# Pacing the indirect gathers of source rows on the GpSimd queue in the first layer of the quick path

A Trainium2 kernel in raw Bass, reviewed for correctness before it was run.

## The reference

~~~python
import numpy as np
import jax
import jax.numpy as jnp
def _softmax(x, axis=-1):
    return jax.nn.softmax(x, axis=axis)
def _gelu(x):
    return jax.nn.gelu(x, approximate=True)
def _silu(x):
    return jax.nn.silu(x)
def _sigmoid(x):
    return jax.nn.sigmoid(x)
def _layernorm(x, axis=-1, eps=1e-05):
    m = jnp.mean(x, axis=axis, keepdims=True)
    v = jnp.var(x, axis=axis, keepdims=True)
    return (x - m) / jnp.sqrt(v + eps)
def _scatter_add(tgt, idx, src, axis=0):
    return tgt.at[idx].add(src)
def _segment_sum(src, seg, n):
    return jax.ops.segment_sum(src, seg, n)
kernel_name = 'mk_gnn_resnorm_d2_gnn_r8_443f5c'
def setup_inputs(seed: int=0):
    np.random.seed(seed)
    _w = jnp.asarray
    def _rec_inputs():
        import jax
        import jax.numpy as jnp
        _gk = jax.random.key(seed)
        x = -0.000202 + 1 * jax.random.normal(jax.random.fold_in(_gk, 1), (12500, 128), jnp.float32)
        src = jax.random.randint(jax.random.fold_in(_gk, 2), (200000,), 0, 12500, jnp.int32)
        dst = jax.random.randint(jax.random.fold_in(_gk, 3), (200000,), 0, 12500, jnp.int32)
        _o = jnp.argsort(dst, stable=True)
        src = src[_o]
        dst = dst[_o]
        edge_attr_16 = 0.000254156 + 0.999948 * jax.random.normal(jax.random.fold_in(_gk, 11), (200000, 16), jnp.float32)
        edge_type_9 = jax.random.randint(jax.random.fold_in(_gk, 13), (200000,), 0, 9, jnp.int32)
        return (x, src, dst, edge_attr_16, edge_type_9)
    x, src, dst, edge_attr_16, edge_type_9 = _rec_inputs()
    def _L0_gnn_setup():
        import jax, jax.numpy as jnp
        import numpy as np
        NUM_EDGE_TYPES = 8
        HIDDEN = 128
        N_NODES = 6250
        N_EDGES = 75000
        def _gru_cell(x, h, W_ih, W_hh, b_ih, b_hh):
            H = h.shape[-1]
            gi = x @ W_ih.T + b_ih
            gh = h @ W_hh.T + b_hh
            i_r, i_z, i_n = (gi[:, :H], gi[:, H:2 * H], gi[:, 2 * H:])
            h_r, h_z, h_n = (gh[:, :H], gh[:, H:2 * H], gh[:, 2 * H:])
            r = jax.nn.sigmoid(i_r + h_r)
            z = jax.nn.sigmoid(i_z + h_z)
            n = jnp.tanh(i_n + r * h_n)
            return (1.0 - z) * n + z * h
        key = jax.random.key(seed)
        ks = jax.random.split(key, 10)
        H = HIDDEN
        h = jax.random.normal(ks[0], (N_NODES, H), dtype=jnp.float32)
        edge_index = jax.random.randint(ks[1], (2, N_EDGES), 0, N_NODES, dtype=jnp.int32)
        edge_type = jax.random.randint(ks[2], (N_EDGES,), 0, NUM_EDGE_TYPES + 1, dtype=jnp.int32)
        s = 1.0 / np.sqrt(H)
        W_msg = jax.random.uniform(ks[3], (H, H), jnp.float32, -s, s)
        b_msg = jax.random.uniform(ks[4], (H,), jnp.float32, -s, s)
        edge_embed = jax.random.normal(ks[5], (NUM_EDGE_TYPES + 1, H), dtype=jnp.float32)
        W_ih = jax.random.uniform(ks[6], (3 * H, H), jnp.float32, -s, s)
        W_hh = jax.random.uniform(ks[7], (3 * H, H), jnp.float32, -s, s)
        b_ih = jax.random.uniform(ks[8], (3 * H,), jnp.float32, -s, s)
        b_hh = jax.random.uniform(ks[9], (3 * H,), jnp.float32, -s, s)
        return {'h': h, 'edge_index': edge_index, 'edge_type': edge_type, 'num_nodes': N_NODES, 'W_msg': W_msg, 'b_msg': b_msg, 'edge_embed': edge_embed, 'W_ih': W_ih, 'W_hh': W_hh, 'b_ih': b_ih, 'b_hh': b_hh}
    _L0_gnn_all = _L0_gnn_setup()
    _L0_gnn_in = {k: v for k, v in _L0_gnn_all.items() if k in ('W_msg', 'b_msg', 'edge_embed', 'W_ih', 'W_hh', 'b_ih', 'b_hh')}
    del _L0_gnn_all
    def _L1_gnn_setup():
        import jax, jax.numpy as jnp
        import numpy as np
        N, E, H, DE = (6250, 100000, 128, 16)
        BN_EPS = 1e-05
        def _bn_eval(h, g, b, rm, rv):
            return g * (h - rm) * jax.lax.rsqrt(rv + BN_EPS) + b
        def _gin_layer(x, ei, ea, p, concat):
            enc_w, enc_b, w1, b1, g, be, rm, rv, w2, b2 = p
            ee = ea @ enc_w + enc_b
            src = x[ei[1]]
            h = jnp.concatenate([src, ee], axis=1) if concat else src + ee
            agg = jax.ops.segment_sum(h, ei[0], num_segments=x.shape[0])
            h = agg @ w1 + b1
            h = jax.nn.relu(_bn_eval(h, g, be, rm, rv))
            return h @ w2 + b2
        key = jax.random.key(seed)
        ks = jax.random.split(key, 32)
        d = {'x': jax.random.normal(ks[0], (N, H), jnp.float32), 'edge_index': jax.random.randint(ks[1], (2, E), 0, N, jnp.int64 if jax.config.jax_enable_x64 else jnp.int32), 'edge_attr': jax.random.normal(ks[2], (E, DE), jnp.float32), 'self_loop_index': 0, 'self_loop_type': 1, 'enc_w0': jax.random.normal(ks[3], (DE, H), jnp.float32) * 0.1, 'enc_b0': jax.random.normal(ks[4], (H,), jnp.float32) * 0.1, 'w1_0': jax.random.normal(ks[5], (H, 2 * H), jnp.float32) * 0.05, 'b1_0': jax.random.normal(ks[6], (2 * H,), jnp.float32) * 0.05, 'g0': jax.random.normal(ks[7], (2 * H,), jnp.float32), 'be0': jax.random.normal(ks[8], (2 * H,), jnp.float32) * 0.1, 'rm0': jax.random.normal(ks[9], (2 * H,), jnp.float32) * 0.1, 'rv0': jax.random.uniform(ks[10], (2 * H,), jnp.float32, 0.5, 1.5), 'w2_0': jax.random.normal(ks[11], (2 * H, H), jnp.float32) * 0.05, 'b2_0': jax.random.normal(ks[12], (H,), jnp.float32) * 0.05, 'enc_w': jax.random.normal(ks[13], (2, DE, H), jnp.float32) * 0.1, 'enc_b': jax.random.normal(ks[14], (2, H), jnp.float32) * 0.1, 'w1': jax.random.normal(ks[15], (2, 2 * H, 2 * H), jnp.float32) * 0.05, 'b1': jax.random.normal(ks[16], (2, 2 * H), jnp.float32) * 0.05, 'g': jax.random.normal(ks[17], (2, 2 * H), jnp.float32), 'be': jax.random.normal(ks[18], (2, 2 * H), jnp.float32) * 0.1, 'rm': jax.random.normal(ks[19], (2, 2 * H), jnp.float32) * 0.1, 'rv': jax.random.uniform(ks[20], (2, 2 * H), jnp.float32, 0.5, 1.5), 'w2': jax.random.normal(ks[21], (2, 2 * H, H), jnp.float32) * 0.05, 'b2': jax.random.normal(ks[22], (2, H), jnp.float32) * 0.05}
        return d
    _L1_gnn_all = _L1_gnn_setup()
    _L1_gnn_in = {k: v for k, v in _L1_gnn_all.items() if k in ('enc_w0', 'enc_b0', 'w1_0', 'b1_0', 'g0', 'be0', 'rm0', 'rv0', 'w2_0', 'b2_0', 'enc_w', 'enc_b', 'w1', 'b1', 'g', 'be', 'rm', 'rv', 'w2', 'b2')}
    del _L1_gnn_all
    return {'x': x, 'src': src, 'dst': dst, 'edge_attr_16': edge_attr_16, 'edge_type_9': edge_type_9, 'L0_gnn_W_msg': _L0_gnn_in['W_msg'], 'L0_gnn_b_msg': _L0_gnn_in['b_msg'], 'L0_gnn_edge_embed': _L0_gnn_in['edge_embed'], 'L0_gnn_W_ih': _L0_gnn_in['W_ih'], 'L0_gnn_W_hh': _L0_gnn_in['W_hh'], 'L0_gnn_b_ih': _L0_gnn_in['b_ih'], 'L0_gnn_b_hh': _L0_gnn_in['b_hh'], 'L1_gnn_enc_w0': _L1_gnn_in['enc_w0'], 'L1_gnn_enc_b0': _L1_gnn_in['enc_b0'], 'L1_gnn_w1_0': _L1_gnn_in['w1_0'], 'L1_gnn_b1_0': _L1_gnn_in['b1_0'], 'L1_gnn_g0': _L1_gnn_in['g0'], 'L1_gnn_be0': _L1_gnn_in['be0'], 'L1_gnn_rm0': _L1_gnn_in['rm0'], 'L1_gnn_rv0': _L1_gnn_in['rv0'], 'L1_gnn_w2_0': _L1_gnn_in['w2_0'], 'L1_gnn_b2_0': _L1_gnn_in['b2_0'], 'L1_gnn_enc_w': _L1_gnn_in['enc_w'], 'L1_gnn_enc_b': _L1_gnn_in['enc_b'], 'L1_gnn_w1': _L1_gnn_in['w1'], 'L1_gnn_b1': _L1_gnn_in['b1'], 'L1_gnn_g': _L1_gnn_in['g'], 'L1_gnn_be': _L1_gnn_in['be'], 'L1_gnn_rm': _L1_gnn_in['rm'], 'L1_gnn_rv': _L1_gnn_in['rv'], 'L1_gnn_w2': _L1_gnn_in['w2'], 'L1_gnn_b2': _L1_gnn_in['b2']}
def reference(x, src, dst, edge_attr_16, edge_type_9, L0_gnn_W_msg, L0_gnn_b_msg, L0_gnn_edge_embed, L0_gnn_W_ih, L0_gnn_W_hh, L0_gnn_b_ih, L0_gnn_b_hh, L1_gnn_enc_w0, L1_gnn_enc_b0, L1_gnn_w1_0, L1_gnn_b1_0, L1_gnn_g0, L1_gnn_be0, L1_gnn_rm0, L1_gnn_rv0, L1_gnn_w2_0, L1_gnn_b2_0, L1_gnn_enc_w, L1_gnn_enc_b, L1_gnn_w1, L1_gnn_b1, L1_gnn_g, L1_gnn_be, L1_gnn_rm, L1_gnn_rv, L1_gnn_w2, L1_gnn_b2):
    import jax
    import jax.numpy as jnp
    def _L0_gnn_ref(h, edge_index, edge_type, num_nodes, W_msg, b_msg, edge_embed, W_ih, W_hh, b_ih, b_hh):
        import jax, jax.numpy as jnp
        import numpy as np
        NUM_EDGE_TYPES = 8
        HIDDEN = 128
        N_NODES = 6250
        N_EDGES = 75000
        def _gru_cell(x, h, W_ih, W_hh, b_ih, b_hh):
            H = h.shape[-1]
            gi = x @ W_ih.T + b_ih
            gh = h @ W_hh.T + b_hh
            i_r, i_z, i_n = (gi[:, :H], gi[:, H:2 * H], gi[:, 2 * H:])
            h_r, h_z, h_n = (gh[:, :H], gh[:, H:2 * H], gh[:, 2 * H:])
            r = jax.nn.sigmoid(i_r + h_r)
            z = jax.nn.sigmoid(i_z + h_z)
            n = jnp.tanh(i_n + r * h_n)
            return (1.0 - z) * n + z * h
        src = edge_index[0]
        dst = edge_index[1]
        src_h = h[src] @ W_msg.T + b_msg
        emb = edge_embed[jnp.clip(edge_type, 0, NUM_EDGE_TYPES)]
        msg = src_h + emb
        messages = jax.ops.segment_sum(msg, dst, num_segments=num_nodes)
        h_new = _gru_cell(messages, h[:num_nodes], W_ih, W_hh, b_ih, b_hh)
        result = jnp.zeros_like(h).at[:num_nodes].set(h_new)
        return result
    def _L1_gnn_ref(x, edge_index, edge_attr, self_loop_index, self_loop_type, enc_w0, enc_b0, w1_0, b1_0, g0, be0, rm0, rv0, w2_0, b2_0, enc_w, enc_b, w1, b1, g, be, rm, rv, w2, b2):
        import jax, jax.numpy as jnp
        import numpy as np
        N, E, H, DE = (6250, 100000, 128, 16)
        BN_EPS = 1e-05
        def _bn_eval(h, g, b, rm, rv):
            return g * (h - rm) * jax.lax.rsqrt(rv + BN_EPS) + b
        def _gin_layer(x, ei, ea, p, concat):
            enc_w, enc_b, w1, b1, g, be, rm, rv, w2, b2 = p
            ee = ea @ enc_w + enc_b
            src = x[ei[1]]
            h = jnp.concatenate([src, ee], axis=1) if concat else src + ee
            agg = jax.ops.segment_sum(h, ei[0], num_segments=x.shape[0])
            h = agg @ w1 + b1
            h = jax.nn.relu(_bn_eval(h, g, be, rm, rv))
            return h @ w2 + b2
        n = x.shape[0]
        loops = jnp.arange(n, dtype=edge_index.dtype)
        ei = jnp.concatenate([edge_index, jnp.stack([loops, loops])], axis=1)
        sl_attr = jnp.zeros((n, edge_attr.shape[1]), edge_attr.dtype)
        sl_attr = sl_attr.at[:, self_loop_index].set(jnp.asarray(self_loop_type, edge_attr.dtype))
        ea = jnp.concatenate([edge_attr, sl_attr], axis=0)
        p0 = (enc_w0, enc_b0, w1_0, b1_0, g0, be0, rm0, rv0, w2_0, b2_0)
        h = jax.nn.relu(_gin_layer(x, ei, ea, p0, concat=False))
        for i in range(2):
            pi = tuple((a[i] for a in (enc_w, enc_b, w1, b1, g, be, rm, rv, w2, b2)))
            h = _gin_layer(h, ei, ea, pi, concat=True)
            if i < 1:
                h = jax.nn.relu(h)
        return h
    edge_index = jnp.stack([src, dst])
    x = _layernorm(x + _L0_gnn_ref(x, edge_index, edge_type_9, 12500, L0_gnn_W_msg, L0_gnn_b_msg, L0_gnn_edge_embed, L0_gnn_W_ih, L0_gnn_W_hh, L0_gnn_b_ih, L0_gnn_b_hh), axis=-1)
    x = _layernorm(x + _L1_gnn_ref(x, edge_index, edge_attr_16, 0, 1, L1_gnn_enc_w0, L1_gnn_enc_b0, L1_gnn_w1_0, L1_gnn_b1_0, L1_gnn_g0, L1_gnn_be0, L1_gnn_rm0, L1_gnn_rv0, L1_gnn_w2_0, L1_gnn_b2_0, L1_gnn_enc_w, L1_gnn_enc_b, L1_gnn_w1, L1_gnn_b1, L1_gnn_g, L1_gnn_be, L1_gnn_rm, L1_gnn_rv, L1_gnn_w2, L1_gnn_b2), axis=-1)
    return x
_drawn_inputs = setup_inputs
def setup_inputs(seed=0):
    import zlib
    import numpy as np
    out = dict(_drawn_inputs(seed))
    spreads = {}
    factors = {'L0_gnn_W_msg': 3.723,
     'L0_gnn_W_hh': 7.959,
     'L0_gnn_b_ih': 7.31,
     'L0_gnn_b_hh': 33.428,
     'L1_gnn_enc_w0': 3.347,
     'L1_gnn_b1_0': 6.456,
     'L1_gnn_be0': 3.437,
     'L1_gnn_rm0': 3.897,
     'L1_gnn_b2_0': 3.073,
     'L1_gnn_b1': 8.0,
     'L1_gnn_be': 8.0,
     'L1_gnn_rm': 7.074,
     'L1_gnn_b2': 8.0}
    for name, (base, spread) in spreads.items():
        noise = np.random.default_rng([zlib.crc32(name.encode()), seed]).standard_normal(out[name].shape)
        drawn = base * np.exp(spread * noise) if base else spread * noise
        out[name] = jnp.asarray(drawn.astype(out[name].dtype))
    for name, factor in factors.items():
        out[name] = (out[name] * factor).astype(out[name].dtype)
    return out
~~~

## The kernel before

This version passed the check below.

Parts that the change does not touch are left out, as marked.

~~~python
import concourse.bass as bass
from concourse import mybir
from concourse.alu_op_type import AluOpType as ALU
from contextlib import ExitStack
F32 = mybir.dt.float32
BF16 = mybir.dt.bfloat16
F16 = mybir.dt.float16
F32R = mybir.dt.float32r
U16 = mybir.dt.uint16
U8 = mybir.dt.uint8
I32 = mybir.dt.int32
ACT = mybir.ActivationFunctionType
X = mybir.AxisListType.X
P = 128
N = 12500
NB = 98
NP = NB * P
NX = NP + P
E = 200000
C = 1563
RW = 20
SKEW = 41
EPS = 1e-5
PADS = 0
GT = 4
GB = 7
NGR = NB // GB
J = 15
ND = NB * J
JX = J
XD = 4 * JX
QS0 = 16 * JX - 2
K = 7
TS = [(K + 1) // 2, K // 2]
TO = [0, TS[0]]
LT = TS[0]
LR = 6
NS = NB * K
TRASH = ND + NS
CP = 1564
NTQ = TRASH + CP
SG = 25
BD = 4 * J
HALF = 2 * J
MR = 5
RM = 6
AH = 4
HB = [0, 16, 32, BD - 4, BD]
NQ0 = (C + GT - 1) // GT
QL = 2 * NB
LEAD = 4
ROW_AT = [13 * i // 8 for i in range(8)]
XC = 3 * P + 51
QR = 16
TC = 56
XW = 400
OFF_ROW = 8
IX = 49
DR = 4
NT = C + NB
NTP = 1664
NTF = 1624
W0 = 64
NBIN = NB + 1
W5 = 5
NG5 = 313
CH = 8
CW = CH * W5
NCH = (NG5 + CH - 1) // CH
RC = 64
NRC = NTP // RC
NK = (NP + 511) // 512
# ... lines 73 to 97 left out
WIN = windows()
NG = WIN[-1].g0 + WIN[-1].groups
HEAD = WIN[1].hi
CUTS = {0: [16, 36], 1: [36]}
# ... lines 102 to 113 left out
PIECES = pieces()
# ... lines 115 to 117 left out
NULLS_FIRST = 4
LAG = 3
PACE = 54
CLAG = 4
HU = 13
# ... lines 123 to 130 left out
CARRY = carries()
# ... lines 132 to 151 left out
UNITS = units()
TURNED = [x for x in UNITS if x.turn is not None]
CELLS = [(m, i) for m, x in enumerate(UNITS) for i in range(x.n)]
# ... lines 155 to 160 left out
NEA = (JX + 1) // 2 * 6
CUT_U = [0, 5, 9, HU, 17, 21, SG]
# ... lines 163 to 173 left out
BATCH = [Batch(6 * p + i, p, a, b) for p in range((JX + 1) // 2) for i, (a, b) in enumerate(zip(CUT_U, CUT_U[1:]))]
# ... lines 175 to 195 left out
UNIT_AT, UNIT_REST = beside()
XAT = {6 + 2 * i: i for i in range(SG)}
# ... lines 198 to 215 left out
NGRP, NODE = [], []
# ... lines 217 to 219 left out
PLACE = {4 * x.u + i: x.n0 + i for x in NGRP for i in range(x.nb)}
# ... lines 221 to 235 left out
SLOTS = first_schedule()
INDEX_AT = [range(NS // IX * k // len(SLOTS), NS // IX * (k + 1) // len(SLOTS)) for k in range(len(SLOTS))]
COUNTED = {s[0]: i for i, s in enumerate(SLOTS) if s[1]}
GATHERED = {s[0]: i for i, s in enumerate(SLOTS) if s[1] is False}
def summed_beside(r):
    return max(2 * r - 2, GATHERED[QS0 + r - QR] + 1 if r >= QR else 0)
def rows_summed(n):
    return sum(1 if x.dense else 2 for x, _ in NODE[:n + 1])
def stored(g):
    return 16 * (g // 2 + 1)
def tiles_of(q, tiles):
    return min(GT, tiles - GT * q)
def rows_value(q, ring):
    return sum(16 * tiles_of(p + QS0, C) for p in range(q % ring, q + 1, ring))
ORDER = list(range(J, SG)) + list(range(J))
# ... lines 251 to 260 left out
GRP = [Group(k) for k in range(3 * SG)]
# ... lines 262 to 265 left out
ENC = 7
FIRST = Steps({15: 0, 27: 1, 37: 2}, 4, 5, (9, 10), 15, 20, 21, 22, 23, 10, 13)
LATER = Steps({9: 0, 21: 1, 31: 2}, 0, None, (6, 7), 12, 17, 18, 19, 20, 9, 12)
# ... lines 269 to 274 left out
WIDE = [0]
# ... lines 276 to 288 left out
def first_rows(i):
    return sum(16 * tiles_of(q + QS0, C) for q in range(i, NQ0 - QS0, QR))
def rows_out(f):
    return 16 * sum(1 + (ORDER[g] == SG - 1) for g in range(f % 2, f + 1, 2))
# ... lines 293 to 313 left out
class Agg:
# ... lines 315 to 323 left out
    def n(self, q):
        return min(GT, self.tiles - GT * q)
    def rows_value(self, q):
        return 16 * (GT * (q // 4) + self.n(q))
    def hot_value(self, q):
# ... lines 329 to 333 left out
def general(nc, ctx, kept, used, gathers, x, dst, src, typ, ea, wmsgT, wihT, whhT, emb, bmsg, bih, bhh, encT, w1a, w1b, w2, pv, out):
    WM, WI, WH, EC, W1A, W1B, W2, MM, EB, PV, SCL, IOTA, DIF, TRI, IDN, ONE, V17, EP, ZER, FL, FW = kept.tensors
    PS = kept.banks
    spare = [Later(s) for s in used]
    def sb(name, shape, dt=F32):
        return ctx.enter_context(nc.sbuf_tensor(name, shape, dt))
    def new(name):
        return Later(gathers.pop())
    def sem(name):
        return spare.pop() if spare else Later(Sem(ctx.enter_context(nc.semaphore(name))))
    RBd = nc.dram_tensor("rec_b", (P * NTP, 3), F32).ap()
    RAd = nc.dram_tensor("rec_a", (P * NTP, RW), F32).ap()
    X1d = nc.dram_tensor("x1_rows", (NP, P), F32).ap()
    H1d = nc.dram_tensor("h1_rows", (NP, P), F32).ap()
    H2d = nc.dram_tensor("h2_rows", (NP, P), F32).ap()
    BIG = sb("BIG", [P, 2 * NX])
    XR = sb("XR", [P, 6800])
    DR = sb("DR", [P, 8192])
    SRCi = sb("SRCi", [P, C], I32)[:, :]
    BT = BIG[64:97, NX + 9600:NX + 9600 + NTP].bitcast(I32)
    G = sb("G", [P, 4, GT, P])
    S_ = sb("S", [P, 4, GT, P])
    BR = BIG[64:65, NX + 8000:NX + 9536].rearrange("p (a n) -> p a n", a=3)
    IDB = sb("IDB", [P, P], BF16)
    ONB = sb("ONB", [P, 1], BF16)
    CNT = sb("CNT", [P, 2, NBIN])
    BASE = sb("BASE", [P, 2, NBIN])
    SM = sb("SM", [P, 4, 100])
    SMI = sb("SMI", [P, 2, 100], I32)
    SC = sb("SC", [P, 4, 4])
    SCI = sb("SCI", [P, 2, 4], I32)
    TEND = sb("TEND", [1, 2, NB])
    tables_ready = []
    AGG = BIG[:, 0:NX]
# ... lines 368 to 378 left out
    TYPF = dq(1564)
    dq(144)
    HI = dq(788).bitcast(BF16)
    TMPI = DR[:, 4060:4060 + C].bitcast(I32)
    JUNK = [DR[:, 4060 + 788 * i:4060 + 788 * (i + 1)].bitcast(BF16) for i in range(2)]
    GE = DR[:, 4060:4060 + NTP // 2].bitcast(BF16)
    IOTT = DR[:, 6368:6368 + NTP]
    dw = carve(DR[:, 4060:])
    OH = [dw(248).bitcast(BF16)[:, 0:W5 * NBIN].rearrange("p (c b) -> p c b", b=NBIN) for _ in range(4)]
    PRD = [dw(W5 * NBIN).rearrange("p (c b) -> p c b", b=NBIN) for _ in range(2)]
    RNK = [dw(CW) for _ in range(2)]
    RKI = [dw(3 * CW).bitcast(I32).rearrange("p (a c) -> p a c", a=3) for _ in range(2)]
    hi_ = carve(BIG[:, NX:2 * NX])
    RECB = hi_(3 * C).rearrange("p (c w) -> p c w", w=3)
    POSB = hi_(C).bitcast(I32)
    xr = carve(XR)
    POSA = xr(C).bitcast(I32)
    DSTi = xr(C).bitcast(I32)
    RELS = xr(782).bitcast(BF16)
    EAR = [xr(CW * 16).rearrange("p (c w) -> p c w", w=16) for _ in range(2)]
    RECA = [xr(CW * RW).rearrange("p (c w) -> p c w", w=RW) for _ in range(2)]
    NULA = XR[:, 3908:3908 + 52 * RW].rearrange("p (c w) -> p c w", w=RW)
    NULB = XR[:, 5188:5188 + 416 * 3].rearrange("p (c w) -> p c w", w=3)
# ... lines 402 to 404 left out
    RAR = [xr2(RC * RW).rearrange("p (c w) -> p c w", w=RW) for _ in range(3)]
    IDXA = xr2(NTP).bitcast(I32)
    RELA = xr2(NTP // 2).bitcast(BF16)
# ... lines 408 to 410 left out
    OT = [dr0(GT * 9).rearrange("p (c w) -> p c w", w=9) for _ in range(4)]
    dr = carve(DR)
    XB = [dr(P) for _ in range(4)]
    XMT = [dr(2 * P) for _ in range(2)]
    RZ = [dr(2 * P) for _ in range(2)]
    TN = [dr(P) for _ in range(2)]
    DD = [dr(2 * P) for _ in range(2)]
    ST = [dr(GB * 8).rearrange("p (c w) -> p c w", w=8) for _ in range(2)]
    dy = carve(DR[:, 6368:])
    Y = [dy(GB * P).rearrange("p (c w) -> p c w", w=P) for _ in range(2)]
    dr2 = carve(DR)
    HID = [dr2(1024).rearrange("p (c w) -> p c w", w=512) for _ in range(2)]
    TRS = [dr2(512).rearrange("p (c w) -> p c w", w=P) for _ in range(2)]
    XO = [dr2(512).rearrange("p (c w) -> p c w", w=P) for _ in range(2)]
    ST2 = [dr2(32).rearrange("p (c w) -> p c w", w=8) for _ in range(2)]
    OUTS = [dr2(512) for _ in range(2)]
# ... lines 427 to 488 left out
    SETUP_ZER, SETUP_NULB, SETUP_NULA, SETUP_C = 4, 6, 8, 11
# ... lines 490 to 498 left out
    def sort_vector(v, S, st):
# ... lines 500 to 555 left out
        R = PS[4][:, 0:W5 * NBIN].rearrange("p (c b) -> p c b", b=NBIN)
# ... lines 557 to 589 left out
    def sort_tensor(t, S):
# ... lines 591 to 606 left out
        R = PS[4][:, 0:W5 * NBIN].rearrange("p (c b) -> p c b", b=NBIN)
# ... lines 608 to 671 left out
    def agg_tensor(t, A, after):
        width = A.width
        for q in range(A.groups):
            n, sl, b = A.n(q), q % 4, q % 2
            t.wait_ge(A.got[sl].sem, A.got[sl].base + A.rows_value(q))
            t.wait_ge(A.hot.sem, A.hot.base + A.hot_value(q))
            if q >= 2:
# ... lines 679 to 708 left out
    def part1_vector(v):
        st = Count(step1)
        q0_set()
        A = aggs[0]
# ... lines 713 to 851 left out
    def part2_vector(v):
        st = Count(step2)
        for lay in range(3):
            layer_set(lay)
            A = aggs[1 + lay]
# ... lines 857 to 963 left out
    def part2_scalar(s):
        for lay in range(3):
            layer_set(lay)
            A = aggs[1 + lay]
# ... lines 968 to 1002 left out
    def part1_tensor(t):
        q0_set()
        A = aggs[0]
# ... lines 1006 to 1063 left out
    def part2_tensor(t):
        for lay in range(3):
            layer_set(lay)
            A = aggs[1 + lay]
# ... lines 1068 to 1097 left out
    def part1_gpsimd(g):
        q0_set()
        A = aggs[0]
# ... lines 1101 to 1149 left out
    def part1_sync(y):
        q0_set()
        A = aggs[0]
# ... lines 1153 to 1188 left out
    def part2_sync(y):
        for lay in range(3):
            layer_set(lay)
            A = aggs[1 + lay]
# ... lines 1193 to 1253 left out
def program(nc, x, dst, src, typ, ea, wmsgT, wihT, whhT, emb, bmsg, bih, bhh, encT, w1a, w1b, w2, pv, out):
    ctx = ExitStack()
    with ctx:
        def sb(name, shape, dt=F32, into=ctx):
            return into.enter_context(nc.sbuf_tensor(name, shape, dt))
        made_sems = []
        def sem(name):
            made_sems.append(Sem(ctx.enter_context(nc.semaphore(name))))
            return made_sems[-1]
        RAd = nc.dram_tensor("rec_q", (P * NTQ, RW), F32).ap()
        Md = nc.dram_tensor("counts", (SG * P, J * 1024), BF16).ap()
        HDd = [nc.dram_tensor(f"h{i}_dense", (P * BD, 2 * P), F32).ap() for i in range(3)]
        HGd = [nc.dram_tensor(f"h{i}_gathered", (NP - P * BD, 3 * P), BF16).ap() for i in range(3)]
        HTd = [nc.dram_tensor(f"h{i}_cols", (P, NP), F32).ap() for i in range(3)]
        XPd = nc.dram_tensor("x_parts", (NX, 3 * P), BF16).ap()
        X1d = nc.dram_tensor("x1_q", (NP, P), F32).ap()
        ADd = nc.dram_tensor("x_sums", (P, 512 * JX), F32).ap()
        TPd = nc.dram_tensor("attr_parts", (34, NP), F32).ap()
# ... lines 1272 to 1276 left out
        WM = sb("WM", [P, P])
        WI = sb("WI", [P, 384])
        WH = sb("WH", [P, 384])
        EC = sb("EC", [P, 51])
# ... lines 1281 to 1283 left out
        MMA = sb("MM", [P, 3, 256])
        MM = MMA[0:17, :, :]
        EB = sb("EB", [96, 2, P])
        PV = sb("PV", [P, 33])
        SCL = sb("SCL", [P, 3, 4])
        IOTA = sb("IOTA", [P, P])
        DIF = sb("DIF", [P, P])
        TRI = sb("TRI", [P, P])
        IDN = sb("IDN", [P, P])
        ONE = sb("ONE", [P, P])
        V17 = sb("V17", [17, 4])
        EP = sb("EP", [P, 1])
        ZER = sb("ZER", [P, 1])
        FL = sb("FL", [1, 8], I32)
        FW = sb("FW", [P, 8])
        NCNT = sb("NCNT", [P, NB])
        IOTH = sb("IOTH", [P, P], F16)
        PS = [ctx.enter_context(nc.psum_tensor(f"ps{i}", [P, 512], F32)) for i in range(8)]
        quick = ExitStack()
        IDXA = sb("IDXA", [P, NS], I32, quick)
        RELA = sb("RELA", [P, NS], F32, quick)
        ECT = sb("ECT", [17, P], F32, quick)
        MMR = sb("MMR", [98, 2, 256], F32R, quick)
        ACS = sb("ACS", [P, NB, 17], F32, quick)
# ... lines 1308 to 1311 left out
        DREL = sb("DREL", [P, C], F32, front)
        TYPF = sb("TYPF", [P, C], F16, front)
        WMI = sb("WMI", [P, 384], F32, front)
        EBI = sb("EBI", [16, 512], F32, front)
        PADX = sb("PADX", [P, 3 * P], BF16, front)
        EBT = sb("EBT", [P, 16], F32, front)
        WMT = sb("WMT", [P, P], F32, front)
        IO256 = sb("IO256", [P, 256], F16, front)
        XMT = sb("XMT", [P, 2, 2 * P], F32, front)
        RZ = sb("RZ", [P, 2, 2 * P], F32, front)
        DD = sb("DD", [P, 2, 2 * P], F32, front)
        Y = sb("Y", [P, 2, 4, P], F32, front)
        PCW = sb("PC", [P, 2, 1024], F32, front)
        PC = PCW[:, :, 0:768].bitcast(BF16).rearrange("p q (b a f) -> p q b a f", b=4, a=3)
        PCR = PCW[:, :, :].bitcast(F32R).rearrange("p q (b a f) -> p q b a f", b=4, a=2)
        TY0 = sb("TY0", [P, 4, 9], F32, front)
        TAS = PCW[:, :, 768:836].rearrange("p q (c k) -> p q c k", k=17)
        RT = sb("RT", [P, 4, P], F32, front)
        XT = sb("XT", [P, 2, 512], F32, front)
        MT = sb("MT", [P, 3, 1024], BF16, front)
        MTB = sb("MTB", [P, 2, 2048], BF16, front)
        XPS = sb("XPS", [P, 3, 4, 3, P], BF16, front)
        IOTM = sb("IOTM", [P, 7, NB // 7 + 2], F16, front)
        I258 = sb("I258", [P, 3, 88], F16, front)
        BRR = Y[0:1, 0, :, :].rearrange("p a b -> p (a b)")
        front.close()
        recx0 = XPS[:, :, :, :, :].rearrange("p q b a f -> p (q b a f)").bitcast(F32)
        RECX = [recx0[:, IX * RW * i:IX * RW * (i + 1)].rearrange("p (c w) -> p c w", w=RW) for i in range(2)]
        ECR = XMT[:, :, :].rearrange("p a b -> p (a b)")[:, 0:196].rearrange("p (i n) -> p i n", i=2)
        BRI = DD[0:1, :, :].rearrange("p a b -> p (a b)")[:, 0:512]
        BRH = RZ[0:1, :, :].rearrange("p a b -> p (a b)")[:, 0:512]
# ... lines 1343 to 1352 left out
        DJ = big(CP // 2).bitcast(F16)
        RELS = big(CP // 2).bitcast(F16)
        POSF = big(CP)
        POSI = big(C).bitcast(I32)
        MK = [big(80) for _ in range(2)]
        KEY = [big(80) for _ in range(2)]
        RNK = [big(80) for _ in range(2)]
        TW = [big(80) for _ in range(3)]
        RI = [big(80).bitcast(I32) for _ in range(3)]
        OH = [big(GT * NB // 2).bitcast(F16).rearrange("p (c b) -> p c b", b=NB) for _ in range(3)]
        PRD = [big(GT * NB).rearrange("p (c b) -> p c b", b=NB) for _ in range(2)]
        EAR = [big(64 * 16).rearrange("p (c w) -> p c w", w=16) for _ in range(2)]
        RECA = [big(64 * RW).rearrange("p (c w) -> p c w", w=RW) for _ in range(3)]
        recs0 = big(2 * 2 * 4 * HU * RW)
        RECS = [recs0[:, 8 * HU * RW * i:8 * HU * RW * (i + 1)].rearrange("p (j c w) -> p j c w", j=2, w=RW) for i in range(2)]
        DSI = [big(8 * HU).bitcast(I32).rearrange("p (j c) -> p j c", j=2) for _ in range(2)]
        DSK = [big(8 * HU).rearrange("p (j c) -> p j c", j=2) for _ in range(2)]
        DSW = [big(8 * HU).rearrange("p (j c) -> p j c", j=2) for _ in range(2)]
        EAS = [big(2 * 20 * 51 // 2).bitcast(BF16).rearrange("p (j c a k) -> p j c a k", j=2, a=3, k=17) for _ in range(2)]
        OHS = [big(GT * 66).bitcast(BF16).rearrange("p (c b) -> p c b", b=132) for _ in range(3)]
        OHD = [big(129).bitcast(BF16) for _ in range(8)]
        MST = [mst0[:, 512 * i:512 * (i + 1)].bitcast(BF16).rearrange("p (k c) -> p k c", c=P) for i in range(4)]
        CAR = big(NB).bitcast(F16).rearrange("p (a b) -> p a b", a=2)
        SELH = big(64).bitcast(F16)
        I132 = big(69).bitcast(F16).rearrange("p (a b) -> p a b", a=3)
        TRIH = big(64).bitcast(F16)
        ONEH = big(64).bitcast(F16)
        TMPI = recs0[:, 0:C].bitcast(I32)
        TYPi = recs0[:, 1960:1960 + C].bitcast(I32)
        N0B = mst0[:, 0:1600]
        NULA = mst0[:, 1600:1600 + 49 * RW].rearrange("p (c w) -> p c w", w=RW)
        ring = carve(BIG2)
        XG = ring(QR * GT * XW // 2).bitcast(BF16).rearrange("p (q i w) -> p q i w", q=QR, i=GT)
        SX = ring(QR * GT * 128).bitcast(BF16).rearrange("p (q i w) -> p q i w", q=QR, i=GT)
        SXD = ring(DR * GT * 128).bitcast(BF16).rearrange("p (q i w) -> p q i w", q=DR, i=GT)
        OTD = ring(DR * GT * 8).bitcast(BF16).rearrange("p (q i w) -> p q i w", q=DR, i=GT)
        ADB = ring(1024).rearrange("p (a c) -> p a c", a=2)
        SUMR = ring(288).rearrange("p (a c) -> p a c", a=2)
        T10 = ring(256)[0:16, :].rearrange("p (a c) -> p a c", a=2)
        ST = ring(64).rearrange("p (a b c) -> p a b c", a=2, b=4)
        XB = ring(512).rearrange("p (a c) -> p a c", a=4)
        layers = ExitStack()
        HP = sb("HP", [P, BD, 2, P], F32R, layers)
        MS = sb("MS", [P, MR, 1024], BF16, layers)
        MSR = sb("MSR", [P, RM, 2, 512], F32R, layers)
        GL = sb("GL", [P, LR, LT, 448], BF16, layers)
        SL = sb("SL", [P, LR, LT, P], BF16, layers)
        HTI = sb("HTI", [P, 2, 512], F32, layers)
        AGS = sb("AGS", [P, 512], F32, layers)
        HID = sb("HID", [P, 2, 512], F32, layers)
        HTO = sb("HTO", [P, 2, 512], F32, layers)
        T17 = sb("T17", [17, 2, 512], F32, layers)
        TP = sb("TP", [17, 2, 2, 512], F32R, layers)
        TL = sb("TL", [98, 2, 512], F32R, layers)
        PLW = sb("PCL", [P, 2, 1024], F32, layers)
        PCL = PLW[:, :, 0:768].bitcast(BF16).rearrange("p q (b a f) -> p q b a f", b=4, a=3)
        PLR = PLW[:, :, :].bitcast(F32R).rearrange("p q (b a f) -> p q b a f", b=4, a=2)
        RL = sb("RL", [P, 4, P], F32, layers)
        STL = sb("STL", [P, 2, 4, 8], F32, layers)
        REA = sb("REA", [P, 4 * K * (2 * RW + 51)], F32, layers)
        RECL = REA[:, 0:8 * K * RW].rearrange("p (a c w) -> p a c w", a=2, w=RW)
        EAP = REA[:, 8 * K * RW:4 * K * (2 * RW + 51)].bitcast(BF16).rearrange("p (a c r k) -> p a c r k", a=2, r=3, k=17)
        ER = sb("ER", [P, 4 * K, 17], F32, layers)
        CNT = sb("CNTQ", [17, SG + 1], F32, layers)
        ROW = MMA[:, :, :].rearrange("p a b -> p (a b)")[:, 0:2 * (P + 17)].rearrange("p (a b) -> p a b", a=2)
        MSB = MS[:, :, :].bitcast(U8)
        layers.close()
        XO = REA[:, 0:1024].rearrange("p (a c f) -> p a c f", a=2, c=4)
        YL = REA[:, 1024:2048].rearrange("p (a c f) -> p a c f", a=2, c=4)
# ... lines 1422 to 1447 left out
        idx_made = sem("idx_made")
        rows_in = [sem(f"rows_in{i}") for i in range(QR)]
        q0_hot = sem("q0_onehots")
        q0_sum = sem("q0_sums")
# ... lines 1452 to 1527 left out
        CONST_NULA, CONST_ALL = 3, 13
# ... lines 1529 to 1850 left out
        def slot_onehots(v, k):
# ... lines 1852 to 1856 left out
            elif dense is not None:
                r = q - QS0
                if r >= QR:
                    v.wait_ge(q0_sum.sem, GATHERED[q - QR] + 1)
                first_onehots(v, q, SX[:, r % QR, :, :], XG[:, r % QR, :, 3 * P:3 * P + 9])
        def first_vector(v):
            for i in range(4):
# ... lines 1864 to 2423 left out
        def first_gathered(t, q):
            n, r, k, at = tiles_of(q, C), (q - QS0) % QR, (q + 2) // 4, (q + 2) % 4
            t.wait_ge(rows_in[r].sem, rows_value(q - QS0, QR))
            t.wait_ge(q0_hot.sem, 2 * (GATHERED[q] + 1))
            if at == 0 and k - 3 >= XD:
# ... lines 2429 to 2470 left out
                    f = before - SG
                    t.wait_ge(tp_in[f % 2].sem, 32 * (f // 2 + 1))
                if before:
                    t.wait_ge(hid_act.sem, 2 * before)
                t.wait_ge(agg_done.sem, before + 1)
                for i in range(2):
                    cols = slice(P * i, P * (i + 1))
                    got = t.matmul(PS[4 + i][:, 0:wb], W1A[:, lb, cols], AGS[:, 0:wb], start=True, stop=lb == 0)
                    if lb:
                        got = t.matmul(PS[4 + i][:, 0:wb], MMR[:, lb - 1, cols], TL[:, before % 2, 0:wb], start=False, stop=True)
                    got.then_inc(*hid_mm.inc())
            if step == 1:
                t.wait_ge(hid_act.sem, 2 * before + 2)
                if before:
                    free_rows(t, before - 1)
                if before == SG + 3:
                    t.wait_ge(flags.sem, 3)
                t.matmul(PS[6][:, 0:wb], W2[:, lb, 0, :], HID[:, 0, 0:wb], start=True, stop=False)
                t.matmul(PS[6][:, 0:wb], W2[:, lb, 1, :], HID[:, 1, 0:wb], start=False, stop=True).then_inc(*out_mm.inc())
            if step == 2:
                t.wait_ge(out_act.sem, before + 1)
                for i in range(nb):
                    got = t.transpose(PS[6][:, P * i:P * (i + 1)], HTO[:, before % 2, P * i:P * (i + 1)], IDN[:])
                got.then_inc(*tr_mm.inc())
        def encoded_tensor(t, before):
            t.wait_ge(t17_done.sem, 2 * before + 1)
            t.matmul(PS[before % 2][:, 0:GRP[before].w], ECT[:], T17[:, before % 2, 0:GRP[before].w], start=False, stop=True,
                     skip_group_check=True).then_inc(*enc_mm.inc())
        def rows_tensor(t, x, g):
            r, c, at = x.group0 + g, g // 2, g % 2
            n, w = x.block0 + c, XC if x.lay == 0 else 3 * P
            bank = PS[3 + 4 * (n % 2)]
            t.wait_ge(rows_in[r % LR].sem, layer_rows(r))
            t.wait_ge(row_hot.sem, r + 1)
            if x.lay == 0:
                t.wait_ge(row_attr.sem, r + 1)
            if at == 0 and n >= 2:
                t.wait_ge(row_red.sem, n - 1)
            for i in range(TS[at]):
                got = t.matmul(bank[:, 0:w], SL[:, r % LR, i, :], GL[:, r % LR, i, 0:w], start=at + i == 0,
                               stop=at == 1 and i == TS[1] - 1, skip_group_check=True)
            got.then_inc(*row_sum.inc())
        def widened(e, g):
            if on_vector(g):
                e.wait_ge(wide_dve.sem, WIDE[g + 1])
            else:
                e.wait_ge(mtb.sem, len(CELLS) // 2 + g + 1 - WIDE[g + 1])
        def layer_tensor(t, k):
            if k == 3 * SG:
                for step in range(3):
                    mlp_tensor(t, step, k - 1)
                return
            x = GRP[k]
            lay, w = x.lay, x.w
            bank = PS[k % 2]
            first = 1 <= k <= SG
            mlp_at = steps_of(k).mlp
            if k >= 2:
                t.wait_ge(agg_done.sem, k - 1)
            for d in range(BD):
                g = HALF * k + d // 2
                if d % 2 == 0:
                    widened(t, g)
                if k % SG == 0 and d in HB:
                    t.wait_ge(hp_in[HB.index(d)].sem, 16 * (lay + 1))
                for part in range(2):
                    got = t.matmul(bank[:, 0:w], HP[:, d, part, :], MSR[:, g % RM, d % 2, 0:w], start=d + part == 0,
                                   stop=lay > 0 and d + part == BD, skip_group_check=True)
                if d % 2:
                    got.then_inc(*m_used.inc())
                for i in range(x.groups):
                    if d == 4 * ROW_AT[i] + 3:
                        rows_tensor(t, x, i)
                if first and d == ENC:
                    encoded_tensor(t, k - 1)
                if k and d in mlp_at:
                    mlp_tensor(t, mlp_at[d], k - 1)
                for c in range(x.nb):
                    if d == turn_at(c):
                        turn_tensor(t, x, c)
            if k == SG + 3:
                t.wait_ge(flags.sem, 2)
                free_rows(t, k - 1)
                t.matmul(PS[6][0:1, 0:1], CNT[:, SG:SG + 1], V17[:, 1:2], start=True, stop=True).then_inc(*flags_pe.inc())
                t.matmul(PS[6][0:1, 1:2], FW[:, 4:5], ONE[:, 0:1], start=True, stop=True).then_inc(*flags_pe.inc())
        def quick_tensor(t):
            sort_tensor(t)
            weights_tensor(t)
            first_tensor(t)
            for k in range(3 * SG + 1):
                layer_tensor(t, k)
            t.wait_ge(tr_mm.sem, 3 * SG)
            t.sem_inc(*done.inc())
        def quick_gpsimd(g):
            g.iota(IOTA[:], [[1, P]], base=0, channel_multiplier=0, allow_small_or_imprecise_dtypes=True).then_inc(*iotas.inc())
            g.iota(DIF[:], [[1, P]], base=0, channel_multiplier=-1, allow_small_or_imprecise_dtypes=True).then_inc(*iotas.inc())
            g.iota(I258[:, :, 0:86], [[86, 3], [1, 86]], base=0, channel_multiplier=0, allow_small_or_imprecise_dtypes=True).then_inc(*iotas.inc())
            g.iota(POSF, [[1, CP]], base=TRASH, channel_multiplier=NTQ, allow_small_or_imprecise_dtypes=True).then_inc(*iotas.inc())
            g.iota(N0B, [[P, 100], [0, 16]], base=-P, channel_multiplier=0, allow_small_or_imprecise_dtypes=True).then_inc(*iotas.inc())
            g.iota(IO256[:], [[1, 256]], base=0, channel_multiplier=0, allow_small_or_imprecise_dtypes=True).then_inc(*iotas.inc())
            g.iota(I132[:, :, 0:44], [[44, 3], [1, 44]], base=0, channel_multiplier=0, allow_small_or_imprecise_dtypes=True).then_inc(*iotas.inc())
            g.wait_ge(nulls.sem, 16 * NULLS_FIRST)
            for x in PIECES:
                q, a = x.w.q, WIN[x.w.q - 1].end if x.w.q else 0
                if q == NULLS_FIRST // 2 and x.first == a:
                    g.wait_ge(nulls_rest.sem, 16 * (TRASH // 49 - NULLS_FIRST))
                g.wait_ge(placed.sem, x.n + 1)
                g.wait_ge(rec_made.sem, 3 + 3 * (q + 1))
                for c in range(x.first, x.end):
                    if q < 24 and (c - x.first) % GT == 0 and ranked_beside(x, c) > x.w.g0 + x.b // GT:
                        g.wait_ge(prod.sem, ranked_beside(x, c))
                    g.indirect_dma_start(
                        out=RAd, out_offset=bass.IndirectOffsetOnAxis(ap=POSI[:, c:c + 1], axis=0),
                        in_=RECA[q % 3][:, c - a, :], in_offset=None).then_inc(*scat[q % 3].inc(16))
            for i in range(4):
                g.wait_ge(m_out[i].sem, 16 * len(range(i, SG * J, 4)))
            for i in range(3):
                g.wait_ge(scat[i].sem, scattered(24 - (24 - i) % 3))
            g.wait_ge(weights_dve.sem, 4)
            for i in range(2):
                g.wait_ge(xp_out[i].sem, stored(SG - 1 - i) + 16 * (i == 0))
            for q in range(QS0, NQ0):
                r = q - QS0
                if summed_beside(r) > 0:
                    g.wait_ge(q0_sum.sem, summed_beside(r))
                for i in range(tiles_of(q, C)):
                    g.indirect_dma_start(
                        out=XG[:, r % QR, i, 0:3 * P], out_offset=None, in_=XPd,
                        in_offset=bass.IndirectOffsetOnAxis(ap=SRCi[:, GT * q + i:GT * q + i + 1], axis=0)).then_inc(*rows_in[r % QR].inc(16))
            g.wait_ge(idx_made.sem, 2 * (NS // IX))
            for i in range(2):
                g.wait_ge(x1_out[i].sem, stored(SG - 1 - i))
                g.wait_ge(pc_out[i].sem, stored(SG - 1 - i))
                g.wait_ge(xt_out[i].sem, stored(SG - 1 - i))
            for lay in range(3):
                if lay:
                    for i in range(2):
                        g.wait_ge(hb_out[i].sem, gathered_stored(lay, i))
                for x in GRP[SG * lay:SG * (lay + 1)]:
                    for r in range(x.group0, x.group0 + x.groups):
                        a = K * (4 * x.u + (r - x.group0) // 2) + TO[r % 2]
                        if r >= LR:
                            g.wait_ge(row_sum.sem, r - LR + 1)
                        for i in range(TS[r % 2]):
                            g.indirect_dma_start(
                                out=GL[:, r % LR, i, 0:3 * P], out_offset=None, in_=HGd[lay],
                                in_offset=bass.IndirectOffsetOnAxis(ap=IDXA[:, a + i:a + i + 1], axis=0)).then_inc(*rows_in[r % LR].inc(16))
            g.wait_ge(row_sum.sem, 3 * QL)
            g.sem_inc(*done.inc())
        def attrs_sync(y, w):
            q, a = w.q, WIN[w.q - 1].end if w.q else 0
            if q >= 2:
                y.wait_ge(rec_made.sem, 3 + 3 * (q - 1))
            y.dma_start(EAR[q % 2][:, 0:w.end - a, :], ea_v[:, a:w.end, :]).then_inc(*ea_in[q % 2].inc(16))
        def cell_records_sync(y, k):
            first = k // 2 * 2
            if k % 2 == 0:
                for q in range(max(0, first - 1), first + 3):
                    y.wait_ge(scat[q % 3].sem, scattered(q))
            if k >= 2:
                y.wait_ge(ohs.sem, last_unit(lambda z: z.half == k - 2) + 1)
            at, w = (0, 4 * HU) if k % 2 == 0 else (4 * HU, NB - 4 * HU)
            for j in range(first, min(first + 2, JX)):
                y.dma_start(RECS[k % 2][:, j % 2, 0:w, :], RAv[:, NB * j + at:NB * j + at + w, :]).then_inc(*recs_in[k % 2].inc(16))
        def blocks_sync(y, k):
            if k == 0:
                for i in range(2):
                    y.wait_ge(xp_out[i].sem, stored(SG - 1 - i))
            if k >= 3:
                y.wait_ge(xd.sem, cells_to(last_unit(lambda z: z.load == k - 3)))
            u = k % SG
            n = min(4, NB - 4 * u)
            y.dma_start(XPS[:, k % 3, 0:n, :, :].rearrange("p b a f -> p b (a f)"),
                        XPd[512 * u:512 * u + P * n, :].rearrange("(b p) f -> p b f", p=P)).then_inc(*xps_in[k % 3].inc(16))
        def sums_out_sync(y, j):
            y.wait_ge(acc_out.sem, j + 1)
            y.dma_start(ADd[:, 512 * j:512 * (j + 1)], XT[:, j % 2, :]).then_inc(*ad_out[j % 2].inc(16))
        def cells_sync(y, m):
            x = UNITS[m]
            if m == 0:
                y.wait_ge(flags.sem, 1)
                cell_records_sync(y, 0)
                for i in range(2):
                    blocks_sync(y, i)
            if x.first:
                if x.u == 4:
                    cell_records_sync(y, 2 * x.pair + 1)
                if x.u == 18 and 2 * x.pair + 2 < JX:
                    cell_records_sync(y, 2 * x.pair + 2)
                if x.load + 2 <= UNITS[-1].load:
                    blocks_sync(y, x.load + 2)
                if x.u == 1 and x.pair:
                    for j in range(x.j - 2, x.j):
                        sums_out_sync(y, j)
            if x.turn is None:
                return
            s = x.turn
            y.wait_ge(mt_out.sem, pairs_to(m))
            if s >= 4:
                y.wait_ge(m_out[s % 4].sem, 16 * (s // 4))
            y.dma_start(MST[s % 4][:, 0:2 * x.n, :], MT[:, m % 3, 0:256 * x.n], transpose=True).then_inc(*turn_out[s % 2].inc(16))
            if s:
                counts_out_sync(y, s - 1)
        def counts_out_sync(y, s):
            x = TURNED[s]
            y.wait_ge(turn_out[s % 2].sem, unit_turned(s))
            y.dma_start(Mv[x.u, :, x.j, 0:256 * x.n], MST[s % 4][:, 0:2 * x.n, :].rearrange("p k c -> p (k c)")).then_inc(*m_out[s % 4].inc(16))
        def x_in_sync(y, i):
            if i >= 2:
                y.wait_ge(rest1.sem, i - 1)
            n = 4 if i < SG - 1 else 2
            y.dma_start(Y[:, i % 2, 0:n, :], x[512 * i:512 * i + P * n, :].rearrange("(b p) f -> p b f", p=P)).then_inc(*xl_in[i % 2].inc(16))
        def x_out_sync(y, i):
            y.wait_ge(part3.sem, i + 1)
            n = 4 if i < SG - 1 else 2
            y.dma_start(XPd[512 * i:512 * i + P * n, :].rearrange("(b p) f -> p b f", p=P),
                        PC[:, i % 2, 0:n, :, :].rearrange("p b a f -> p b (a f)")).then_inc(*xp_out[i % 2].inc(16))
        def sort_sync(y):
            y.dma_start(SRCi[:, 0:HEAD], src[:, 0:HEAD]).then_inc(*idx_head.inc(16))
            y.dma_start(DSTi[:, 0:HEAD], dst[:, 0:HEAD]).then_inc(*idx_head.inc(16))
            for to, frm in ((SRCi[:, HEAD:C], src[:, HEAD:C]), (DSTi[:, HEAD:C], dst[:, HEAD:C]), (TYPi, typ)):
                y.dma_start(to, frm).then_inc(*idx_in.inc(16))
            attrs_sync(y, WIN[0])
            y.wait_ge(consts.sem, CONST_NULA)
            for i in range(NULLS_FIRST):
                y.dma_start(RAv[:, 49 * i:49 * (i + 1), :], NULA).then_inc(*nulls.inc(16))
            attrs_sync(y, WIN[1])
            for w in WIN:
                if 1 <= w.q < 24:
                    attrs_sync(y, WIN[w.q + 1])
                for i in range(w.groups):
                    g = w.g0 + i
                    if g - 3 in XAT:
                        x_out_sync(y, XAT[g - 3])
                    if g + 2 in XAT:
                        x_in_sync(y, XAT[g + 2])
                    at = NULLS_FIRST + 2 * g
                    for k in range(at, min(at + 2, TRASH // 49)):
                        y.dma_start(RAv[:, 49 * k:49 * (k + 1), :], NULA).then_inc(*nulls_rest.inc(16))
                    if w.q == 2 and i == 0:
                        weights_sync(y)
                    for m in UNIT_AT[g]:
                        cells_sync(y, m)
            for m in UNIT_REST:
                cells_sync(y, m)
            counts_out_sync(y, SG * J - 1)
            for j in range((JX - 1) // 2 * 2, JX):
# ... lines 2718 to 2907 left out
        kept = Kept((WM, WI, WH, EC, W1A, W1B, W2, MM, EB, PV, SCL, IOTA, DIF, TRI, IDN, ONE, V17, EP, ZER, FL, FW), PS)
        indirect = scat + rows_in
        used = [s for s in made_sems[:-1] if s not in indirect]
        ways = general(nc, ctx, kept, used, indirect, x, dst, src, typ, ea, wmsgT, wihT, whhT, emb, bmsg, bih, bhh, encT, w1a, w1b,
# ... lines 2912 to 2928 left out
_SHAPE = (12500, 128)
# ... lines 2930 to 2962 left out
def kernel(**inputs):
# ... lines 2964 to 2968 left out
    for name, a in _layout({k: np.asarray(a) for k, a in inputs.items()}).items():
        arrays[f"in_{name}"] = a
        args.append(nc.dram_tensor(f"in_{name}", a.shape, mybir.dt.from_np(a.dtype), kind="ExternalInput").ap())
    args.append(nc.dram_tensor("out_0", _SHAPE, F32, kind="ExternalOutput").ap())
# ... lines 2973 to 2976 left out
~~~

## The change

The loop that gathers source-node rows into the sixteen-slot ring `XG` should not run far ahead of its own transfers. Before it issues group `r`, the GpSimd engine now waits until the previous group's gathers have nearly all arrived, leaving one outstanding so that the queue never drains. The wait reuses the `rows_in` semaphore of the previous slot and the existing `rows_value` count, less one gather's increment of 16.

~~~diff
--- before.py
+++ after.py
@@ -2590,8 +2590,10 @@
             for i in range(2):
                 g.wait_ge(xp_out[i].sem, stored(SG - 1 - i) + 16 * (i == 0))
             for q in range(QS0, NQ0):
                 r = q - QS0
+                if r:
+                    g.wait_ge(rows_in[(r - 1) % QR].sem, rows_value(r - 1, QR) - 16)
                 if summed_beside(r) > 0:
                     g.wait_ge(q0_sum.sem, summed_beside(r))
                 for i in range(tiles_of(q, C)):
                     g.indirect_dma_start(
~~~

## The check

The check is the build for the chip, then a run in the instruction-level simulator with its race detector on. The run must end, and the outputs must be finite and agree with the reference within bounds. The ways it can end:

A. it passes
B. a data race: two accesses to the same memory (SBUF, PSUM or DRAM) that nothing orders, a PSUM bank conflict among them
C. a semaphore race: a wait that different increments can meet, or an increment or clear that is not ordered with a wait and can change what the wait sees
D. deadlock or hang: instructions wait on each other for ever, whether the build finds the cycle, the simulator stops, or the run times out
E. NaN or inf turns up in an output or on the way
F. wrong values: finite, but they differ from the reference by more than the check allows
G. a read of memory that was never written or still holds another tile's data, or an access out of bounds
H. the build refuses the kernel: no space, an operand or instruction that the hardware rules do not allow, or a check of the builder such as low-precision accumulation
I. the chip stops the program with an error

## The review, before the run

The only new instruction is `g.wait_ge(rows_in[(r - 1) % QR].sem, rows_value(r - 1, QR) - 16)`, before each group's gathers except the first. No address, shape, dtype or increment changes.

**Trip counts.** `QS0 = 16*15-2 = 238` and `NQ0 = 391`, so `r` runs from 0 to 152 and the wait is issued 152 times. Only q = 390 has three tiles, and it is r = 152, which is never the previous group. Every waited group therefore issues four gathers, each with `.inc(16)`. The thresholds are 48 for r = 1, 112 for r = 17 (slot 0 again), and 640 - 16 = 624 for r = 152 (slot 7).

**Deadlock.** All increments for group r-1 come from gathers that the same engine issued on the trip before. The threshold lies below their total, and nothing shown clears the semaphore in between. The wait needs no other engine, so it adds no cycle with `q0_sum`. Closed.

**Data ordering in `XG`.** Slot reuse is still guarded by `g.wait_ge(q0_sum.sem, summed_beside(r))`, which for r >= 16 covers the sum of group r-16. The reader still waits for the full count in `t.wait_ge(rows_in[r].sem, rows_value(q - QS0, QR))`. An extra wait cannot weaken either. `XPd` is complete before the loop through the two `xp_out` waits. Closed.

**Later users of `rows_in`.** The layer gathers continue the same totals through `layer_rows`, and no increment was added. Closed.

**Numerics, space, uninitialised reads.** None of these is touched. Closed.

**What meets the new wait.** This place deserves the least trust. Take r = 1. Group 0 has put four indirect DMAs in flight, all incrementing `rows_in[0]` by 16, for a total of 64. The wait asks for 48. No wait stands between the four gathers, so any three of them could satisfy it, and the fourth increment may land before or after the wait passes.

On the chip it is looser still. The Trainium skill's "DMA: Bandwidth & Descriptors" page says that each of the sixteen DMA engines posts its own +1, and that DMAs sharing a semaphore can fill one another's counts. A value of 48 therefore need not mean that any three gathers have finished. Issuing all four from one queue does not order their completions either.

From r = 17 on, the earlier rounds of the slot are settled. Group r-1 was issued only after the `q0_sum` wait for group r-17, whose sum had waited for the full count. Again four unordered increments compete for three places, so the pattern repeats on all 152 trips.

The surrounding code avoids this form. `nulls` is split from `nulls_rest` so that the first four stores can be awaited as a complete set. `hp_in` has one semaphore per piece of `HB`. `xl_in`, `xp_out` and `turn_out` alternate by parity. The other `rows_in` wait in this phase uses the full total. If partial counts of same-queue DMAs were acceptable, much of that splitting would be unnecessary.

Nothing reads data on the strength of the new wait, so values should stay right. A detector that checks semaphores would still object, because the set of increments behind the wait is not determined. The remaining way to pass is a detector that treats completions on one GpSimd queue as ordered, or that ignores a wait on which no data depends.

Chances: A 0.13, B 0.02, C 0.81, D 0.02, E 0.00, F 0.01, G 0.00, H 0.01, I 0.00.

Forecast: C

## The result

The version failed with a semaphore race.

~~~text
SemaphoreRace: Pool (I-77868) waits for semaphore $135 rows_in0 >= 48, which can be met by Pool (I-77856) (incremented it to 16), Pool (I-77859) (incremented it to 32), Pool (I-77862) (incremented it to 48) and also by Pool (I-77859) (incremented it to 32), Pool (I-77862) (incremented it to 48), Pool (I-77865) (incremented it to 64): on hardware the wait may pass after either.
~~~

## The repair

A later version passed the same check. Against the failing version:

~~~diff
--- before.py
+++ after.py
@@ -2585,23 +2585,23 @@
             for i in range(4):
                 g.wait_ge(m_out[i].sem, 16 * len(range(i, SG * J, 4)))
             for i in range(3):
                 g.wait_ge(scat[i].sem, scattered(24 - (24 - i) % 3))
             g.wait_ge(weights_dve.sem, 4)
             for i in range(2):
                 g.wait_ge(xp_out[i].sem, stored(SG - 1 - i) + 16 * (i == 0))
             for q in range(QS0, NQ0):
                 r = q - QS0
-                if r:
-                    g.wait_ge(rows_in[(r - 1) % QR].sem, rows_value(r - 1, QR) - 16)
                 if summed_beside(r) > 0:
                     g.wait_ge(q0_sum.sem, summed_beside(r))
                 for i in range(tiles_of(q, C)):
+                    if r and i == 1:
+                        g.wait_ge(rows_in[(r - 1) % QR].sem, rows_value(r - 1, QR))
                     g.indirect_dma_start(
                         out=XG[:, r % QR, i, 0:3 * P], out_offset=None, in_=XPd,
                         in_offset=bass.IndirectOffsetOnAxis(ap=SRCi[:, GT * q + i:GT * q + i + 1], axis=0)).then_inc(*rows_in[r % QR].inc(16))
             g.wait_ge(idx_made.sem, 2 * (NS // IX))
             for i in range(2):
                 g.wait_ge(x1_out[i].sem, stored(SG - 1 - i))
                 g.wait_ge(pc_out[i].sem, stored(SG - 1 - i))
                 g.wait_ge(xt_out[i].sem, stored(SG - 1 - i))
             for lay in range(3):
~~~

## Which parts matter

Each of these was run through the same check:

- only the part of the repair at lines 2594 to 2595 (from `if r:`) of the failing version: passed the check
- only the part of the repair at lines 2599 to 2599 (from `g.indirect_dma_start(`) of the failing version: failed with a semaphore race, as before

## Why

**The fault.** It is this pair of lines, in the loop over `q` that fills the ring `XG`:

`if r:`
`g.wait_ge(rows_in[(r - 1) % QR].sem, rows_value(r - 1, QR) - 16)`

On the trip r = 0, q is `QS0` = 238 and `tiles_of(q, C)` is 4. GpSimd issues four indirect gathers, and each adds 16 to `rows_in[0]` on completion, so the total is 64. On the trip r = 1 the new wait asks for `rows_value(0, QR) - 16` = 48. For slot 0 only this trip gives 48; the next trip that waits on the slot is r = 17, with 112. The reported `rows_in0 >= 48` is therefore the wait of trip r = 1, and the four Pool instructions in the message are the four gathers of group 0.

No wait stands between those four gathers, and being issued from one queue does not order their completions. Any three of the four bring the semaphore to 48. The message names two such sets. One is I-77856, I-77859 and I-77862, the first three. The other is I-77859, I-77862 and I-77865, which leaves out the first and counts the fourth. The wait has no single set of increments behind it, which is what the tool objects to.

By the same arithmetic every later trip has this form. From r = 17 on, the slot's earlier rounds are settled before group r-1 is issued, but its four fresh increments still compete for three places. The message reports only the wait for 48, so the later trips rest on the code alone.

**The repair.** The runs of parts decide which change matters. Removing `if r:` and its wait, with nothing added, passed. Adding the new wait before `g.indirect_dma_start(` while keeping the old one failed with the same race. The removal is the cure, and the added wait is not needed to pass.

The added lines,

`if r and i == 1:`
`g.wait_ge(rows_in[(r - 1) % QR].sem, rows_value(r - 1, QR))`

put the pacing back in a form with one meaning. The threshold is now the full count, 64 for r = 1, and only all four gathers of group r-1 can meet it. The wait comes after the first gather of group r has been issued. One transfer can thus still be outstanding, but it increments another semaphore, `rows_in[r % QR]`, and cannot fill the count.

This is a cure and not a silencing. The ambiguous condition is gone, and no ordering of data rested on it: the reader waits for the full count in `t.wait_ge(rows_in[r].sem, rows_value(q - QS0, QR))`, and reuse of a slot is guarded by `q0_sum`.

**Not settled.** No run shows whether either form of pacing changes the kernel's time. No run shows the failing version going past this wait, so its output values are not run.

## On a chip

A chip would probably give the right values, because in the code shown nothing reads `XG` or reuses a slot on the strength of this wait; only the pacing would vary. The Trainium skill's "DMA: Bandwidth & Descriptors" page says that the sixteen engines each post their own +1 and that DMAs in flight on one semaphore can fill each other's counts, so 48 need not mean that three whole gathers have landed. This was not run on a chip.

## The review in hindsight

The review forecast C and was right. The deciding step was to put numbers to the new threshold: "Group 0 has put four indirect DMAs in flight, all incrementing `rows_in[0]` by 16, for a total of 64. The wait asks for 48." From there it needed only that no wait separates the four gathers, so that "any three of them could satisfy it". The tool's message names two such sets of three, on that semaphore and at that threshold.

It also kept two questions apart: whether any data depends on the wait, which it closed with the reader's full-count wait and `q0_sum`, and whether the wait itself has one meaning. Finding the data safe did not lead it to a pass.

Its claim that "the pattern repeats on all 152 trips" follows from the code, but the message confirms only the first.

## What to carry to other kernels

When a wait is added on a semaphore that several DMAs in flight share, list the increments that can be outstanding at that point and ask whether exactly one set of them reaches the threshold. A threshold that needs some but not all of several unordered DMAs of equal increment fails this test, even when they come from one queue and no data depends on the wait. To pace a queue with some work still in flight, wait for the full count of the earlier group after issuing part of the next group on a different semaphore; the repaired version did this and passed.
